# A change to a kernel

A Trainium2 kernel in raw Bass. Each change is traced through the code before it is run; then its result is given, and at the end why.

## The inputs

From the reference program:

~~~python
kernel_name = 'mk_decoder_postln_d1_seqx_r2_098e56'
~~~

The reference program's inputs, by name, type and shape:

~~~text
x: float32 [4, 1024, 512]
ctx_1024: float32 [4, 1024, 512]
mask_BxSxS2_ik1: int32 [4, 1024, 1024]
L0_attn_Wa: float32 [512, 16]
L0_attn_ba: float32 [16]
L0_attn_We: float32 [512, 16]
L0_attn_be: float32 [16]
L0_attn_Wi: float32 [512, 512]
L0_attn_Wo: float32 [512, 512]
L0_attn_Wv: float32 [512, 512]
L0_attn_Wout: float32 [512, 512]
L0_attn_chi: float32 [16]
L0_attn_beta_p: float32 [16]
L0_attn_iv_p: float32 [16]
L0_attn_ov_p: float32 [16]
L0_xattn_Wq: float32 [512, 512]
L0_xattn_bq: float32 [512]
L0_xattn_Wk: float32 [512, 512]
L0_xattn_bk: float32 [512]
L0_xattn_Wv: float32 [512, 512]
L0_xattn_bv: float32 [512]
L0_xattn_Wo: float32 [512, 512]
L0_xattn_bo: float32 [512]
L0_ffn_sim_matrix: float32 [512, 16]
L0_ffn_gates: float32 [16]
L0_ffn_q_proj: float32 [16, 512, 64]
L0_ffn_k_proj: float32 [16, 512, 64]
L0_ffn_v_proj: float32 [16, 512, 64]
L0_ffn_o_proj: float32 [16, 64, 512]
~~~

## The kernel

This version passes the check below. Parts that the changes do not touch are left out, as marked.

~~~python
import math
from contextlib import ExitStack
import concourse.bass as bass
from concourse import mybir
P = 128
B, S, D, H = 4, 1024, 512, 16
DH = D // H
KT = D // P
TT = S // P
CH = 512
NC_ = S // CH
PAIRS = H // 2
VW = DH + 2
EPS = 1e-5
# ... lines 15 to 20 stand in the diff
ACT = mybir.ActivationFunctionType
AX = mybir.AxisListType
F32 = mybir.dt.float32
# ... lines 24 to 27 left out
def attention_steps(masked):
    smax = lambda p: [("smax", p, h, t, c) for h in range(2) for t in range(TT) for c in range(NC_)]
    steps = [("Q", g, c) for g in range(KT) for c in range(NC_)]
    steps += [("K", 0, c) for c in range(NC_)]
    rest = [] if masked else [("EX",)] + [("AP", c) for c in range(NC_)]
# ... lines 33 to 81 stand in the diff
    ctx = ExitStack()
    with ctx:
        used = [0]
# ... lines 85 to 89 left out
        def sb(name, shape, dt=F32, at=None):
            n = wide[dt]
            for k in shape[1:]:
                n *= k
            if at is None:
                at = start + used[0]
                used[0] += -(-n // 64) * 64
                assert used[0] + 64 <= size, (name, used[0], size)
            t = nc.alloc_sbuf_tensor_at(f"{name}_{int(masked)}", shape, dt, offset=at)
            place[name] = at
            return t
        place = {}
        sem = lambda n: ctx.enter_context(nc.semaphore(f"{n}_{int(masked)}"))
        stack = sb("stack", [P, SLOTS, 4, S], F32R)
        x_hi = stack[:, 1, :, :]
        x_lo = stack[:, 2, :, :]
# ... lines 106 to 108 left out
        qk = sb("qk", [P, 4, S], F32R)
        v_ext = sb("v_ext", [P, TT, H, VW])
        w0 = sb("w0", [P, 2, KT, D], F32R)
        probs = sb("probs", [P, PRING, S])
# ... lines 113 to 122 stand in the diff
        stats = sb("stats", [P, 6])
        mv = sb("mv", [P, TT, 2])
        sd = sb("sd", [P, TT])
        rstd = sb("rstd", [P, TT])
        tmp = sb("tmp", [P, TT])
        xts = sb("xts", [P, 2, KT, P], at=place["u"])
        if masked:
            mask_q = sb("mask_q", [P, TT, S], BF16)
            mask_k = sb("mask_k", [P, TT, S], FP8)
            mstage = sb("mstage", [P, 2, CH], I32)
            eye8 = sb("eye8", [P, P], FP8)
# ... lines 134 to 142 left out
        else:
            apx = sb("apx", [P, NC_, CH])
# ... lines 145 to 154 left out
        psum = lambda n, shape: ctx.enter_context(nc.psum_tensor(f"{n}_{int(masked)}", shape, F32))
        work = [psum(f"work{b}", [P, CH]) for b in range(2)]
        scores = [psum(f"scores{b}", [P, S]) for b in range(2)]
        acc = psum("acc", [P, NC_, CH])
        const_in = sem("const_in")
        turn_sem = sem("turn_sem")
        setup = sem("setup")
        apart = sem("apart")
        work_full = [sem(f"work_full{b}") for b in range(2)]
        work_free = [sem(f"work_free{b}") for b in range(2)]
        stage_full = [sem(f"stage_full{b}") for b in range(2)]
        stage_free = sem("stage_free")
        chunk_ready = sem("chunk_ready")
        proj_done = sem("proj_done")
        group_split = sem("group_split")
        ones_set = sem("ones_set")
        stacked = [sem(f"stacked{s}") for s in range(SLOTS)]
        mrow_ready = sem("mrow_ready")
        mrow_in = [sem(f"mrow_in{s}") for s in range(SLOTS)]
        st_full = sem("st_full")
# ... lines 175 to 180 stand in the diff
        res_ready = sem("res_ready")
        ct_split = sem("ct_split")
        out_done = sem("out_done")
# ... lines 184 to 190 left out
        if masked:
# ... lines 192 to 194 left out
            maskk_ready = sem("maskk_ready")
# ... lines 196 to 198 left out
        else:
            gate_sum = sem("gate_sum")
            gate_exp = sem("gate_exp")
# ... lines 202 to 208 stand in the diff
        chunks += [("wv", 0), ("wv", 1), ("wo", 0), ("wo", 1)]
        NCH = len(chunks)
        chunk_no = {c: n for n, c in enumerate(chunks)}
        upto = lambda what: max(n for n, c in enumerate(chunks) if c[0] == what) + 1
        projections = ("wq", "wk", "wv", "wo")
# ... lines 214 to 220 stand in the diff
            n = use_no[step]
            eng.wait_ge(work_full[n % 2], i * PER + n // 2 + 1)
            return work[n % 2], work_free[n % 2]
        def alone(eng):
            eng.sem_inc(apart, 1)
        block = ctx.enter_context(nc.Block(f"layer{int(masked)}"))
        @block.sync
        def _(sp):
            consts = [(eye, io["eye"]), (neg_eye, io["neg_eye"]), (sel_den, io["sel_den"])]
# ... lines 230 to 238 left out
            else:
                sp.dma_start(sel_ap[:, :, :], io["sel_ap"]).then_inc(const_in, 16)
                sp.dma_start(wsm_raw[:, :, 0:H], io["wa"].rearrange("(k p) h -> p k h", p=P)).then_inc(const_in, 16)
                sp.dma_start(wsm_raw[:, :, H:2 * H], io["we"].rearrange("(k p) h -> p k h", p=P)).then_inc(const_in, 16)
                sp.dma_start(bsm[:, 0:H], io["ba"].partition_broadcast(P)).then_inc(const_in, 16)
                sp.dma_start(bsm[:, H:2 * H], io["be"].partition_broadcast(P)).then_inc(const_in, 16)
# ... lines 245 to 257 left out
            sp.wait_ge(setup, 3)
            with sp.Fori(0, B) as i:
                def load_chunk(n):
                    what, k = chunks[n]
                    sp.wait_ge(stage_free, 1 + i * NCH + max(n - 1, 0))
# ... lines 263 to 281 left out
                def stack_pair(p):
                    s = p % SLOTS
                    sp.wait_ge(group_split, i * KT + p // 2 + 1)
                    alone(sp)
                    if p >= SLOTS:
                        sp.wait_ge(st_full, 1 + i * H * TT + 2 * TT * (p - SLOTS + 1))
                    elif p > 0:
                        sp.wait_ge(proj_done, 1 + i * 4 + 3)
# ... lines 290 to 301 stand in the diff
                    sp.dma_start(stack[3 * DH:3 * DH + 1, p % SLOTS, 0:2, :].bitcast(F32),
                                 mrow[:, :].bitcast(F32)).then_inc(mrow_in[p % SLOTS], 16)
                for n in range(chunk_no[("wk", 0)]):
                    load_chunk(n)
                if masked:
                    load_masks(io["mask_q"], 0)
                for n in range(chunk_no[("wk", 0)], before_group0):
                    load_chunk(n)
                stack_pair(0)
                for n in range(before_group0, NCH - 2):
                    load_chunk(n)
# ... lines 313 to 322 stand in the diff
                        stack_pair(p + 2)
                    if p + 1 < PAIRS and p > 0:
                        max_row(p + 1)
                    if p == 5:
                        sp.wait_ge(group_split, i * KT + KT)
                        alone(sp)
# ... lines 329 to 331 left out
        def _(pool):
# ... lines 333 to 345 left out
            pool.drain().then_inc(setup, 1)
            with pool.Fori(0, B) as i:
                def split_chunk(n):
                    what, k = chunks[n]
                    hi, lo = chunk_parts(what, k)
                    if what == "x" and k == 0:
                        pool.wait_ge(st_full, 1 + i * H * TT)
# ... lines 353 to 365 stand in the diff
                    split(stage[:, n % 2, :], hi, lo).then_inc(stage_free, 1)
                    pool.drain()
                    pool.engine_nop().then_inc(chunk_ready, 1)
                def split_group(g):
# ... lines 370 to 376 stand in the diff
                            pool.wait_ge(work_free[n % 2], 1 + i * PER + n // 2 + 1)
                    if g == 1:
                        for c in range(NC_):
                            n = use_no[("K", KT - 1, c)]
                            pool.wait_ge(work_free[n % 2], 1 + i * PER + n // 2 + 1)
                    if g == 0:
                        pool.wait_ge(out_done, 1 + i * TT)
                    alone(pool)
                    split(q_raw[:, g, :], qk[:, 0, :], qk[:, 1, :])
# ... lines 386 to 394 left out
                pool.wait_ge(proj_done, 1 + i * 4 + 3)
# ... lines 396 to 399 left out
                pool.engine_nop().then_inc(ones_set, 1)
# ... lines 401 to 409 left out
                        pool.tensor_tensor(y[:, t, :], y[:, t, :], bo[:, :], ALU.add)
                        pool.drain()
                    pool.engine_nop().then_inc(bo_added, 1)
# ... lines 413 to 421 stand in the diff
                    part = lambda k: qk[:, t % 4, k * D:(k + 1) * D].rearrange("p (g n) -> p g n", g=KT)
                    split(q_raw[:, :, t * P:(t + 1) * P], part(0), part(1)).then_inc(ct_split, 1)
                    pool.drain()
        @block.tensor
        def _(pe):
            pe.wait_ge(setup, 3)
            pe.wait_ge(const_in, 16 * (7 if masked else 27))
            with pe.Fori(0, B) as i:
                def parts(out, hi_l, lo_l, hi_r, lo_r):
                    for k in range(KT):
                        for n, (a, b) in enumerate(((hi_l, hi_r), (hi_l, lo_r), (lo_l, hi_r))):
                            last = pe.matmul(out, a(k), b(k), start=(k == 0 and n == 0),
                                             stop=(k == KT - 1 and n == 2))
# ... lines 435 to 491 stand in the diff
                                     lambda k: x_hi[:, k, c * CH:(c + 1) * CH],
                                     lambda k: x_lo[:, k, c * CH:(c + 1) * CH])
                    elif kind == "V":
                        t = step[1]
                        if t == 0:
# ... lines 497 to 503 stand in the diff
                                         lambda k: x_lo[:, k, t * P:(t + 1) * P],
                                         lambda k: wsm[:, 0, k, :], lambda k: wsm[:, 1, k, :])
                    elif kind == "AP":
                        pe.wait_ge(gate_ready, i + 1)
                        for t in range(TT // NC_):
                            last = pe.matmul(bank[0:H, t * P:(t + 1) * P],
                                             gate[:, step[1] * (TT // NC_) + t, 0:H], eye[:, :],
                                             start=True, stop=True)
                    elif kind == "smax":
                        _, p, h, t, c = step
                        if h == 0 and t == 0 and c == 0:
                            smax_ready(p)
                        s = p % SLOTS
                        last = pe.matmul(bank[:, :], stack[0:3 * DH, s, h, t * P:(t + 1) * P],
                                         stack[0:3 * DH, s, 2 + h, c * CH:(c + 1) * CH], start=True, stop=True)
                    elif kind == "mneg":
                        pe.wait_ge(mm_ready, i * PAIRS + step[1] + 1)
                        last = pe.matmul(bank[0:2 * TT, 0:P], mm[:, :], neg_eye[:, :], start=True, stop=True)
                    elif kind == "apx":
                        _, p, c = step
                        pe.wait_ge(ap_ready, (i + 1) * NC_)
# ... lines 525 to 533 stand in the diff
                            for t in range(TT):
                                last = pe.matmul(bank[a:a + DH, h // 4:h // 4 + 1], v_ext[:, t, h, 0:DH],
                                                 ones[:, :], start=(t == 0), stop=(t == TT - 1))
                    elif kind == "RZ":
                        pe.wait_ge(vm_ready, i + 1)
                        pe.wait_ge(chunk_ready, i * NCH + upto("wo"))
                        last = parts(bank[:, :], lambda k: vm[:, 0, k, :], lambda k: vm[:, 1, k, :],
                                     lambda k: w0[:, 0, k, :], lambda k: w0[:, 1, k, :])
                    elif kind == "out":
                        t = step[1]
                        if t == 0:
                            pe.wait_ge(chunk_ready, i * NCH + upto("wo"))
                        pe.wait_ge(ct_split, 1 + i * TT + t + 1)
                        last = parts(bank[:, :], lambda k: qk[:, t % 4, k * P:(k + 1) * P],
                                     lambda k: qk[:, t % 4, D + k * P:D + (k + 1) * P],
                                     lambda k: w0[:, 0, k, :], lambda k: w0[:, 1, k, :])
                    elif kind == "xt":
# ... lines 551 to 553 left out
                        for k in range(KT):
                            last = pe.transpose(bank[:, k * P:(k + 1) * P], y[:, t, k * P:(k + 1) * P], eye[:, :])
                    elif kind == "pad":
                        last = pe.matmul(bank[0:2 * TT, 0:P], mm[:, :], neg_eye[:, :], start=True, stop=True)
                    last.then_inc(work_full[n % 2], 1)
                    if step in (("Q", KT - 1, NC_ - 1), ("K", KT - 1, NC_ - 1), ("V", TT - 1), ("out", TT - 1)):
                        pe.drain().then_inc(proj_done, 1)
# ... lines 561 to 563 left out
        def _(act):
# ... lines 565 to 574 left out
            with act.Fori(0, B) as i:
                for step in steps:
                    kind = step[0]
                    if kind in ("Q", "K"):
                        _, g, c = step
# ... lines 580 to 591 left out
                    elif kind == "EX":
                        act.wait_ge(gate_sum, i + 1)
                        act.activation(gate[:, :, :], gate[:, :, :], ACT.Exp, scale=-1.0).then_inc(gate_exp, 1)
                    elif kind == "AP":
                        bank, free = wait_full(act, i, step)
                        c = step[1]
                        act.activation(ap_t[0:H, c * CH:(c + 1) * CH], bank[0:H, :], ACT.Copy).then_inc(free, 1)
                        act.drain().then_inc(ap_ready, 1)
                    elif kind == "mneg":
                        bank, free = wait_full(act, i, step)
                        p = step[1]
                        if p > 0:
                            s = (p - 1) % SLOTS
                            act.wait_ge(mrow_in[s], (i * len(pair_slots[s]) + pair_slots[s].index(p - 1) + 1) * 16)
                        act.activation(mrow[:, :], bank[0:2 * TT, 0:P], ACT.Copy).then_inc(free, 1)
                        act.drain().then_inc(mrow_ready, 1)
                    elif kind == "apx":
                        bank, free = wait_full(act, i, step)
                        _, p, c = step
                        act.wait_ge(u_ready, 1 + (i * PAIRS + p) * NC_)
                        act.activation(apx[:, c, :], bank[:, :], ACT.Copy).then_inc(free, 1)
                        act.drain().then_inc(apx_ready, 1)
                    elif kind == "RZ":
                        bank, free = wait_full(act, i, step)
                        act.activation(rz[:, :], bank[:, :], ACT.Copy).then_inc(free, 1)
                        act.drain().then_inc(rz_ready, 1)
                    elif kind == "pad":
                        bank, free = wait_full(act, i, step)
# ... lines 620 to 633 stand in the diff
                            act.wait_ge(var_ready, i + 1)
                            act.activation(sd[:, :], tmp[:, :], ACT.Sqrt).then_inc(sd_ready, 1)
# ... lines 636 to 648 left out
            act.wait_ge(stored, 1 + B * 16)
            for b in range(2):
# ... lines 651 to 657 stand in the diff
                dve.memset(v_ext[:, :, :, DH:VW], 1.0)
                dve.tensor_scalar(eye8[:, :], eye[:, :], 16384.0, None, ALU.mult, saturate=False)
            else:
                dve.memset(v_ext[:, :, :, DH + 1:VW], 1.0)
# ... lines 662 to 682 left out
                for k in range(KT):
                    dve.tensor_scalar(y[:, k, :], wo_as_is[:, k, :], turn[:, 5, k:k + 1], None, ALU.mult)
                dve.drain()
                for k in range(KT):
                    dve.scalar_tensor_tensor(out=y[:, k, :], in0=wo_swapped[:, k, :], scalar=turn[:, 7, k:k + 1],
                                             in1=y[:, k, :], op0=ALU.mult, op1=ALU.add)
                dve.drain().then_inc(turn_sem, 1)
            dve.drain().then_inc(setup, 1)
            with dve.Fori(0, B) as i:
                def take_sums(p):
                    dve.wait_ge(pv_done, 1 + i * PAIRS * TT + (p + 1) * TT)
                    if p == 0:
                        for b in range(2):
                            dve.wait_ge(xt_stored[b], 1 + i * (TT // 2) * 16)
                    for c in range(NC_):
                        if masked:
                            dve.tensor_copy(u[:, c, :], acc[:, c, :]).then_inc(u_ready, 1)
                        else:
                            dve.wait_ge(apx_ready, (i * PAIRS + p) * NC_ + c + 1)
                            dve.tensor_tensor(u[:, c, :], acc[:, c, :], apx[:, c, :], ALU.mult).then_inc(u_ready, 1)
                def maxima(p):
                    if p > 0:
                        n = use_no[("mneg", p - 1)]
                        dve.wait_ge(work_full[n % 2], i * PER + n // 2 + 1)
                    alone(dve)
                    dve.drain()
                    m = mx[:, p % 2, :].rearrange("p (n c) -> p n c", c=NC_)
                    if masked:
                        dve.tensor_tensor(mm[:, :], m[:, :, 0], m[:, :, 1], ALU.max)
                        dve.drain()
                        dve.tensor_scalar(mm[:, :], mm[:, :], ABSENT, None, ALU.max).then_inc(mm_ready, 1)
                    else:
                        dve.tensor_tensor(mm[:, :], m[:, :, 0], m[:, :, 1], ALU.max).then_inc(mm_ready, 1)
                for step in steps:
                    kind = step[0]
                    if step == ("Q", 0, 0) and masked:
                        for t in range(TT):
                            for c in range(NC_):
                                n = NC_ * t + c
                                dve.wait_ge(mstage_full[n % 2], (i * NC_ * TT + n // 2 + 1) * 16)
                                dve.tensor_scalar(mask_q[:, t, c * CH:(c + 1) * CH], mstage[:, n % 2, :], 0,
                                                  MASKED, ALU.is_equal, ALU.mult).then_inc(mstage_free, 1)
                        dve.drain()
# ... lines 726 to 732 stand in the diff
                                dve.wait_ge(mstage_full[n % 2], (i * NC_ * TT + n // 2 + 1) * 16)
                                alone(dve)
                                dve.tensor_scalar(mask_k[:, t, c * CH:(c + 1) * CH], mstage[:, n % 2, :], 0,
                                                  MASKED / 16384.0, ALU.is_equal, ALU.mult, saturate=False).then_inc(mstage_free, 1)
                        dve.drain().then_inc(maskk_ready, 1)
                    if kind == "V":
                        t = step[1]
                        bank, free = wait_full(dve, i, step)
                        val = bank[:, :].rearrange("p (h d) -> p h d", h=H)
                        if masked:
                            dve.tensor_tensor(v_ext[:, t, :, 0:DH], val,
                                              bv[:, :].rearrange("p (h d) -> p h d", h=H), ALU.add).then_inc(free, 1)
                        else:
                            dve.tensor_tensor(v_ext[:, t, :, 0:DH], val,
                                              gate[:, t, H:2 * H].unsqueeze(2).to_broadcast([P, H, DH]),
                                              ALU.mult).then_inc(free, 1)
                    elif kind == "EX":
# ... lines 750 to 761 left out
                        dve.tensor_copy(v_ext[:, :, :, DH:DH + 1], gate[:, :, H:2 * H].unsqueeze(3))
                    elif kind == "smax":
                        _, p, h, t, c = step
                        bank, free = wait_full(dve, i, step)
                        j = (h * TT + t) * NC_ + c
                        if masked:
                            alone(dve)
                            dve.tensor_tensor_reduce(bank[:, :], bank[:, :], mask_q[:, t, c * CH:(c + 1) * CH],
                                                     1.0, -3e38, ALU.add, ALU.max,
# ... lines 771 to 777 stand in the diff
                        dve.tensor_scalar(vmean[:, :], bank[:, 0:KT], 1.0 / S, None, ALU.mult).then_inc(free, 1)
                        dve.drain()
                        wide_mean = vmean[:, :].unsqueeze(2).to_broadcast([P, KT, P])
                        dve.tensor_copy(vm[:, 0, :, :], wide_mean)
                        dve.drain()
# ... lines 783 to 818 stand in the diff
                        if t == 0:
                            dve.wait_ge(res_in, i * 16 + 16)
# ... lines 821 to 825 left out
                        if t == TT - 1:
# ... lines 827 to 839 left out
                            for q in range(TT):
                                dve.tensor_scalar(y[:, q, :], y[:, q, :], mv[:, q, 0:1], rstd[:, q:q + 1],
                                                  ALU.subtract, ALU.mult).then_inc(x_ready, 1)
E = 16
HD = 64
WIDE = E * HD
FK = WIDE // P
RING = 4
INV = HD ** -0.5
XC = 256
def ffn_steps():
    steps = [("LG",)] + [("proj", w, t) for w in range(6) for t in range(TT)]
# ... lines 852 to 867 left out
def expert_layer(nc, io):
    steps = ffn_steps()
    PER = len(steps) // RING
    use_no = {s: n for n, s in enumerate(steps)}
    ctx = ExitStack()
    with ctx:
# ... lines 874 to 877 left out
        def sb(name, shape, dt=F32, at=None):
            n = 4
            for k in shape[1:]:
                n *= k
            if at is None:
                at = start + used[0]
                used[0] += -(-n // 64) * 64
                assert used[0] + 64 <= size, (name, used[0], size)
            place[name] = at
            return nc.alloc_sbuf_tensor_at(f"{name}_e", shape, dt, offset=at)
        place = {}
        sem = lambda n: ctx.enter_context(nc.semaphore(f"{n}_e"))
# ... lines 890 to 898 left out
        part = sb("part", [P, HD])
# ... lines 900 to 904 left out
        eye = sb("eye", [P, P])
# ... lines 906 to 928 left out
        bank_of = [ctx.enter_context(nc.psum_tensor(f"work{b}_e", [P, CH], F32)) for b in range(RING)]
        const_in = sem("const_in")
        setup = sem("setup")
# ... lines 932 to 934 left out
        work_free = [sem(f"work_free{b}") for b in range(RING)]
# ... lines 936 to 943 left out
        proj_done = sem("proj_done")
# ... lines 945 to 968 left out
        def wait_full(eng, i, step):
            n = use_no[step]
            eng.wait_ge(work_full[n % RING], i * PER + n // RING + 1)
            return bank_of[n % RING], work_free[n % RING]
        def alone(eng):
            eng.sem_inc(apart, 1)
        block = ctx.enter_context(nc.Block("experts"))
        @block.sync
        def _(sp):
# ... lines 978 to 1010 left out
        def _(pool):
# ... lines 1012 to 1028 left out
        def _(pe):
# ... lines 1030 to 1105 left out
        def _(act):
# ... lines 1107 to 1116 left out
            with act.Fori(0, B) as i:
                for step in steps:
# ... lines 1119 to 1137 left out
                    elif kind == "score":
# ... lines 1139 to 1141 left out
                        act.activation(prob[:, qt % 2, c * CH:c * CH + keys(qt, c)], bank[:, 0:keys(qt, c)], ACT.Exp,
                                       scale=INV, bias=nmax[:, qt, 0:1], accum_out=total[:, qt, c:c + 1])\
                           .then_inc(free, 1)
                        act.drain().then_inc(prob_ready, 1)
                    elif kind == "prob_t":
                        _, qt, c = step
# ... lines 1148 to 1152 left out
                    elif kind == "mixed_t":
                        _, qt, g = step
# ... lines 1155 to 1167 left out
        def _(dve):
# ... lines 1169 to 1207 left out
            with dve.Fori(0, B) as i:
                for step in steps:
# ... lines 1210 to 1269 left out
                    elif kind == "proj":
                        _, w, t = step
                        bank, free = wait_full(dve, i, step)
                        prod = weighted[:, t % 2, :]
                        dve.tensor_tensor(prod.rearrange("p (e d) -> p e d", d=HD),
                                          bank[:, :].rearrange("p (e d) -> p e d", d=HD),
                                          rw[:, t, (w % 2) * 8:(w % 2) * 8 + 8].unsqueeze(2)
                                          .to_broadcast([P, 8, HD]), ALU.mult).then_inc(free, 1)
# ... lines 1278 to 1287 left out
                    elif kind == "score":
                        _, qt, c = step
# ... lines 1290 to 1321 left out
                    elif kind == "mixed_t":
                        _, qt, g = step
# ... lines 1324 to 1326 left out
                        dve.tensor_tensor(dst(1), bank_of[n % RING][:, :], dst(0).bitcast(F32), ALU.subtract)\
                           .then_inc(work_free[n % RING], 1)
                        dve.drain().then_inc(lo_ready, 1)
                    elif kind == "out":
# ... lines 1331 to 1337 left out
                        if t == TT - 1:
# ... lines 1339 to 1349 left out
                            dve.tensor_tensor(rstd[:, :], rstd[:, :], sd[:, :], ALU.mult)
                            dve.drain()
                            for q in range(TT):
                                dve.tensor_scalar(y[:, q, :], y[:, q, :], mv[:, q, 0:1], rstd[:, q:q + 1],
                                                  ALU.subtract, ALU.mult).then_inc(y_ready, 1)
def constants():
    import numpy as np
# ... lines 1357 to 1367 stand in the diff
    for p in range(PAIRS):
        for h in range(2):
            ap[2 * p + h, p, 64 * h:64 * h + DH + 1] = 1.0
            ap[H, p, 64 * h + DH + 1] = 1.0
    return {"eye": eye, "neg_eye": -eye, "sel_den1": sel[False], "sel_den2": sel[True], "sel_ap": ap, "sign": sign,
            "causal": np.where(np.arange(P)[None, :] > np.arange(P)[:, None], np.float32(-1e30), np.float32(0)),
            "lower": np.tril(np.ones((E, E), np.float32), -1)}
# ... lines 1375 to 1377 left out
def program(nc, ins, out):
# ... lines 1379 to 1381 left out
    attention(nc, False, dict(
        q_src=ins["x_t"], kv_src=ins["x_t"], res=ins["x"], wq=ins["L0_attn_Wi"], wk=ins["L0_attn_Wo"],
        wv=ins["L0_attn_Wv"], wo=ins["L0_attn_Wout"], wo_swapped=ins["Wout_swapped"],
# ... lines 1385 to 1387 left out
        sel_den=ins["sel_den1"], sel_ap=ins["sel_ap"], sign=ins["sign"]))
    attention(nc, True, dict(
# ... lines 1390 to 1392 left out
        sel_den=ins["sel_den2"]))
    expert_layer(nc, dict(
        src_t=x2_t, res=x2, sim=ins["L0_ffn_sim_matrix"], gates=ins["L0_ffn_gates"], wq=ins["q_proj_t"],
        wk=ins["k_proj_t"], wv=ins["v_proj_t"], wo=ins["o_proj"], out=out, eye=ins["eye"],
        causal=ins["causal"], lower=ins["lower"]))
def kernel(**inputs):
# ... lines 1399 to 1418 left out
    ins = {name: nc.dram_tensor(name, a.shape, mybir.dt.from_np(a.dtype), kind="ExternalInput").ap()
# ... lines 1420 to 1424 left out
~~~

## The check

Each version is built for the chip and then run in the instruction-level simulator with its race detector on. The run must end, and the outputs must be finite and agree with the reference within bounds. A version can fail by a data race, a semaphore race, a deadlock, NaN or inf, wrong values, a read of memory that it has not written, or a refusal by the build. The simulator fills memory that was never written with NaN and refuses most reads of bytes that still belong to an earlier tile.

## Change 1, to the kernel above

~~~diff
--- before.py
+++ after.py
@@ -15,6 +15,7 @@
 SCALE = DH ** -0.5
 MASKED = -57344.0 * 16384.0
 ABSENT = -1e8
+STACK_DMAS = 6
 SLOTS = 3
 PRING = 4
 ALU = mybir.AluOpType
@@ -33,49 +34,63 @@
     rest += [("K", g, c) for g in range(1, KT) for c in range(NC_)] + [("V", t) for t in range(TT)]
     first = smax(0)
     lead = 6
-    every = -(-len(first) // (len(rest) - lead))
+    every = -(-len(first) // (len(rest) - lead - 1))
     for n, step in enumerate(rest):
+        if n == len(rest) - 1:
+            steps += first + [("mneg", 0)]
         steps.append(step)
         if n >= lead:
             steps += first[:every]
             first = first[every:]
-    steps += first
     if masked:
         steps.append(("CS",))
-    steps.append(("mneg", 0))
+    GAPS = 4
+    ahead = [m for p in range(1, PAIRS) for m in smax(p)]
+    left = 0
+    due = []
     for p in range(PAIRS):
-        extra = [[] for _ in range(TT)]
-        if p == 0:
-            ahead = smax(1) + smax(2)
-            for kt in range(TT):
-                extra[kt] += ahead[8 * kt:8 * kt + 8]
-            extra[5].append(("mneg", 1))
-        else:
-            extra[1] += [("den", p - 1, c) for c in range(NC_)]
-            if 2 <= p + 1 < PAIRS:
-                extra[2].append(("mneg", p + 1))
-            if p + 2 < PAIRS:
-                ahead = smax(p + 2)
-                for kt in range(1, TT):
-                    extra[kt] += ahead[5 * (kt - 1):5 * kt]
-        if masked:
-            if p == 2:
-                extra[3].append(("RZ",))
-        else:
-            extra[6] += [("apx", p, c) for c in range(NC_)]
+        extra = {}
+        if p > 0:
+            extra[7] = [("den", p - 1)]
+            extra[11] = [("bc", p - 1, 0)]
+            extra[13] = [("bc", p - 1, 1)]
+        if masked and p == 2:
+            extra[15] = [("RZ",)]
+        if not masked:
+            extra[20] = [("apx", p, 0)]
+            extra[22] = [("apx", p, 1)]
         for kt in range(TT):
-            steps.append(("st", p, kt))
-            steps += extra[kt]
-        steps.append(("tail", p))
-    steps += [("den", PAIRS - 1, c) for c in range(NC_)]
+            before = (p, kt - 1) if kt else (p - 1, TT - 1)
+            work = [("st", p, kt, h) for h in range(2)] + [("pv", *before, c) for c in range(NC_)]
+            for g in range(GAPS):
+                if work[g][1] >= 0:
+                    steps.append(work[g])
+                n = GAPS * kt + g
+                steps += extra.get(n, [])
+                if due:
+                    left += 1
+                    if left >= 3:
+                        steps.append(due.pop(0))
+                        left = 0
+                rate = (0 if n < GAPS else 2 if n % 2 else 1) if p == 0 else 1
+                for _ in range(rate):
+                    if ahead:
+                        m = ahead.pop(0)
+                        steps.append(m)
+                        if m[2:] == (1, TT - 1, NC_ - 1):
+                            due.append(("mneg", m[1]))
+                            left = 0
+    assert not ahead and not due
+    steps += [("pv", PAIRS - 1, TT - 1, c) for c in range(NC_)]
+    steps += [("den", PAIRS - 1)] + [("bc", PAIRS - 1, c) for c in range(NC_)]
     steps += [("out", t) for t in range(TT)]
     steps += [("xt", t) for t in range(TT)]
-    if sum(s[0] not in ("st", "tail") for s in steps) % 2:
+    if sum(s[0] not in ("st", "pv") for s in steps) % 2:
         steps.append(("pad",))
     return steps
 def attention(nc, masked, io):
     steps = attention_steps(masked)
-    uses = [s for s in steps if s[0] not in ("st", "tail")]
+    uses = [s for s in steps if s[0] not in ("st", "pv")]
     PER = len(uses) // 2
     use_no = {s: n for n, s in enumerate(uses)}
     pair_slots = [[p for p in range(PAIRS) if p % SLOTS == s] for s in range(SLOTS)]
@@ -113,10 +128,10 @@
         w1 = sb("w1", [P, 2, KT, D], F32R, at=place["probs"])
         stage = sb("stage", [P, 2, S])
         u = sb("u", [P, NC_, CH])
-        r = sb("r", [P, CH])
+        r = sb("r", [P, TT, 2])
         eye = sb("eye", [P, P])
         neg_eye = sb("neg_eye", [P, P])
-        sel_den = sb("sel_den", [P, P])
+        sel_den = sb("sel_den", [P, 2])
         mx = sb("mx", [P, 2, 2 * TT * NC_])
         mm = sb("mm", [P, 2 * TT])
         mrow = sb("mrow", [2 * TT, P], F32R)
@@ -175,6 +190,7 @@
         p_full = sem("p_full")
         pv_done = sem("pv_done")
         u_ready = sem("u_ready")
+        r_ready = sem("r_ready")
         ctx_done = sem("ctx_done")
         mm_ready = sem("mm_ready")
         res_in = sem("res_in")
@@ -202,7 +218,7 @@
             gate_ready = sem("gate_ready")
             ap_ready = sem("ap_ready")
             apx_ready = sem("apx_ready")
-        chunks = [("wq", 0), ("wq", 1)] + [("x", k) for k in range(KT)] + [("wk", 0), ("wk", 1)]
+        chunks = [("x", k) for k in range(KT)] + [("wq", 0), ("wq", 1), ("wk", 0), ("wk", 1)]
         if masked:
             chunks += [("x2", k) for k in range(KT)]
         before_group0 = len(chunks)
@@ -214,7 +230,7 @@
         def chunk_parts(what, k):
             if what in ("x", "x2"):
                 return x_hi[:, k, :], x_lo[:, k, :]
-            w = w1 if what == "wk" else w0
+            w = w1 if what in ("wq", "wv") else w0
             half = lambda part: w[:, part, 2 * k:2 * k + 2, :].rearrange("p k n -> p (k n)")
             return half(0), half(1)
         def wait_full(eng, i, step):
@@ -290,12 +306,10 @@
                     alone(sp)
                     for h in range(2):
                         a = DH * ((2 * p + h) % 4)
-                        for j, part in enumerate((0, 1, 0)):
-                            sp.dma_start(stack[DH * j:DH * (j + 1), s, h, :].bitcast(F32),
-                                         qk[a:a + DH, part, :].bitcast(F32)).then_inc(stacked[s], 16)
-                        for j, part in enumerate((2, 2, 3)):
-                            sp.dma_start(stack[DH * j:DH * (j + 1), s, 2 + h, :].bitcast(F32),
-                                         qk[a:a + DH, part, :].bitcast(F32)).then_inc(stacked[s], 16)
+                        for j, (first, step) in enumerate(((0, 2), (1, 1), (0, 3))):
+                            sp.dma_start(stack[DH * j:DH * (j + 1), s, h:h + 3:2, :].bitcast(F32),
+                                         qk[a:a + DH, first:first + step + 1:step, :].bitcast(F32))\
+                              .then_inc(stacked[s], 16)
                 def max_row(p):
                     sp.wait_ge(mrow_ready, i * PAIRS + p + 1)
                     alone(sp)
@@ -313,10 +327,10 @@
                 if masked:
                     load_masks(io["mask_k"], NC_ * TT)
                 stack_pair(1)
+                max_row(0)
                 for n in range(NCH - 2, NCH):
                     load_chunk(n)
                 stack_pair(2)
-                max_row(0)
                 max_row(1)
                 for p in range(1, PAIRS):
                     if p + 2 < PAIRS and p > 0:
@@ -353,13 +367,13 @@
                     if what == "x2" and k == 0:
                         pool.wait_ge(proj_done, 1 + i * 4 + 1)
                     if what == "wq" and k == 0:
+                        pool.wait_ge(pv_done, 1 + i * PAIRS * TT)
+                    if what == "wk" and k == 0:
                         pool.wait_ge(proj_done, 1 + i * 4)
-                    if what == "wk" and k == 0:
-                        pool.wait_ge(pv_done, 1 + i * PAIRS * TT)
                     if what == "wv" and k == 0:
                         pool.wait_ge(proj_done, 1 + i * 4 + 1)
                     if what == "wo" and k == 0:
-                        pool.wait_ge(proj_done, 1 + i * 4 + 3)
+                        pool.wait_ge(proj_done, 1 + i * 4 + 2)
                     nth = [m for m in range(NCH) if m % 2 == n % 2].index(n) + 1
                     pool.wait_ge(stage_full[n % 2], (i * (NCH // 2) + nth) * 16)
                     alone(pool)
@@ -370,7 +384,7 @@
                     if g > 0:
                         for p in (2 * g - 2, 2 * g - 1):
                             s = p % SLOTS
-                            pool.wait_ge(stacked[s], (i * len(pair_slots[s]) + pair_slots[s].index(p) + 1) * 12 * 16)
+                            pool.wait_ge(stacked[s], (i * len(pair_slots[s]) + pair_slots[s].index(p) + 1) * STACK_DMAS * 16)
                     else:
                         for step in [("Q", 0, c) for c in range(NC_)] + [("K", 0, c) for c in range(NC_)]:
                             n = use_no[step]
@@ -413,9 +427,9 @@
                 for t in range(TT):
                     if t == 0:
                         for s in range(SLOTS):
-                            pool.wait_ge(stacked[s], (i + 1) * len(pair_slots[s]) * 12 * 16)
+                            pool.wait_ge(stacked[s], (i + 1) * len(pair_slots[s]) * STACK_DMAS * 16)
                     if t % (TT // NC_) == 0:
-                        pool.wait_ge(ctx_done, i * PAIRS * NC_ + (PAIRS - 1) * NC_ + t // (TT // NC_) + 1)
+                        pool.wait_ge(ctx_done, i * NC_ + t // (TT // NC_) + 1)
                     if t >= 4:
                         pool.wait_ge(out_done, 1 + i * TT + t - 3)
                     alone(pool)
@@ -435,57 +449,57 @@
                     return last
                 def smax_ready(p):
                     s = p % SLOTS
-                    pe.wait_ge(stacked[s], (i * len(pair_slots[s]) + pair_slots[s].index(p) + 1) * 12 * 16)
-                def pv(p, kt):
-                    for h in range(2):
-                        pe.wait_ge(p_full, i * H * TT + 2 * (p * TT + kt) + h + 1)
-                    if kt == 0:
-                        pe.wait_ge(u_ready, 1 + (i * PAIRS + p) * NC_)
-                    for c in range(NC_):
+                    pe.wait_ge(stacked[s], (i * len(pair_slots[s]) + pair_slots[s].index(p) + 1) * STACK_DMAS * 16)
+                for step in steps:
+                    kind = step[0]
+                    if kind == "st":
+                        _, p, kt, h = step
+                        s = p % SLOTS
+                        if kt == 0 and h == 0:
+                            pe.wait_ge(mrow_in[s], (i * len(pair_slots[s]) + pair_slots[s].index(p) + 1) * 16)
+                            if p == 1:
+                                pe.wait_ge(ones_set, i + 1)
+                            if p == 0 and masked:
+                                pe.wait_ge(maskk_ready, i + 1)
+                        n = 2 * (p * TT + kt) + h
+                        if n >= 2:
+                            pe.wait_ge(p_full, i * H * TT + n - 1)
+                        for c in range(NC_):
+                            last = pe.matmul(scores[n % 2][:, c * CH:(c + 1) * CH],
+                                             stack[0:3 * DH + 1, s, 2 + h, kt * P:(kt + 1) * P],
+                                             stack[0:3 * DH + 1, s, h, c * CH:(c + 1) * CH],
+                                             start=True, stop=not masked)
+                            if masked:
+                                last = pe.matmul(scores[n % 2][:, c * CH:(c + 1) * CH], eye8[:, :],
+                                                 mask_k[:, kt, c * CH:(c + 1) * CH], start=False, stop=True)
+                        last.then_inc(st_full, 1)
+                        continue
+                    if step in (("CS",), ("pv", 0, 0, 0)):
+                        for t in (TT - 2, TT - 1):
+                            n = use_no[("V", t)]
+                            pe.wait_ge(work_free[n % 2], 1 + i * PER + n // 2 + 1)
+                    if kind == "pv":
+                        _, p, kt, c = step
+                        if c == 0:
+                            pe.wait_ge(p_full, i * H * TT + 2 * (p * TT + kt) + 2)
+                            if kt == 0:
+                                pe.wait_ge(u_ready, 1 + (i * PAIRS + p) * NC_)
                         for h in range(2):
                             n = 2 * (p * TT + kt) + h
                             last = pe.matmul(acc[64 * h:64 * h + VW, c, :], v_ext[:, kt, 2 * p + h, :],
                                              probs[:, n % PRING, c * CH:(c + 1) * CH],
                                              start=(kt == 0), stop=(kt == TT - 1), skip_group_check=True)
-                    last.then_inc(pv_done, 1)
-                for step in steps:
-                    kind = step[0]
-                    if kind == "st":
-                        _, p, kt = step
-                        s = p % SLOTS
-                        if kt == 0:
-                            pe.wait_ge(mrow_in[s], (i * len(pair_slots[s]) + pair_slots[s].index(p) + 1) * 16)
-                            if p == 1:
-                                pe.wait_ge(ones_set, i + 1)
-                            if p == 0 and masked:
-                                pe.wait_ge(maskk_ready, i + 1)
-                        for h in range(2):
-                            n = 2 * (p * TT + kt) + h
-                            if n >= 2:
-                                pe.wait_ge(p_full, i * H * TT + n - 1)
-                            for c in range(NC_):
-                                last = pe.matmul(scores[n % 2][:, c * CH:(c + 1) * CH],
-                                                 stack[0:3 * DH + 1, s, 2 + h, kt * P:(kt + 1) * P],
-                                                 stack[0:3 * DH + 1, s, h, c * CH:(c + 1) * CH],
-                                                 start=True, stop=not masked)
-                                if masked:
-                                    last = pe.matmul(scores[n % 2][:, c * CH:(c + 1) * CH], eye8[:, :],
-                                                     mask_k[:, kt, c * CH:(c + 1) * CH], start=False, stop=True)
-                            last.then_inc(st_full, 1)
-                        if kt > 0:
-                            pv(p, kt - 1)
-                        continue
-                    if kind == "tail":
-                        pv(step[1], TT - 1)
+                        if c == NC_ - 1:
+                            last.then_inc(pv_done, 1)
                         continue
                     n = use_no[step]
                     bank = work[n % 2]
                     pe.wait_ge(work_free[n % 2], 1 + i * PER + n // 2)
                     if kind in ("Q", "K"):
                         _, g, c = step
-                        w = w0 if kind == "Q" else w1
+                        w = w1 if kind == "Q" else w0
                         if g == 0 and c == 0:
-                            pe.wait_ge(chunk_ready, i * NCH + (upto("x") if kind == "Q" else
+                            pe.wait_ge(chunk_ready, i * NCH + (upto("wq") if kind == "Q" else
                                                                before_group0))
                         last = parts(bank[:, :], lambda k: w[:, 0, k, g * P:(g + 1) * P],
                                      lambda k: w[:, 1, k, g * P:(g + 1) * P],
@@ -497,7 +511,7 @@
                             pe.wait_ge(chunk_ready, i * NCH + upto("wv"))
                         last = parts(bank[:, :], lambda k: x_hi[:, k, t * P:(t + 1) * P],
                                      lambda k: x_lo[:, k, t * P:(t + 1) * P],
-                                     lambda k: w0[:, 0, k, :], lambda k: w0[:, 1, k, :])
+                                     lambda k: w1[:, 0, k, :], lambda k: w1[:, 1, k, :])
                     elif kind == "EX":
                         for t in range(TT):
                             last = parts(bank[:, t * 2 * H:(t + 1) * 2 * H], lambda k: x_hi[:, k, t * P:(t + 1) * P],
@@ -525,9 +539,20 @@
                         last = pe.matmul(bank[:, :], sel_ap[:, p, :], ap_t[:, c * CH:(c + 1) * CH],
                                          start=True, stop=True)
                     elif kind == "den":
+                        p = step[1]
+                        pe.wait_ge(u_ready, 1 + (i * PAIRS + p + 1) * NC_)
+                        for t in range(TT):
+                            at = t * P % CH
+                            last = pe.matmul(bank[:, 2 * t:2 * t + 2], u[:, t * P // CH, at:at + P], sel_den[:, :],
+                                             start=True, stop=True)
+                    elif kind == "bc":
                         _, p, c = step
-                        pe.wait_ge(u_ready, 1 + (i * PAIRS + p) * NC_ + c + 1)
-                        last = pe.matmul(bank[:, :], sel_den[:, :], u[:, c, :], start=True, stop=True)
+                        pe.wait_ge(r_ready, i * PAIRS + p + 1)
+                        for t in range(TT // NC_):
+                            for h in range(2):
+                                last = pe.matmul(bank[64 * h:64 * h + DH, t * P:(t + 1) * P],
+                                                 r[:, c * (TT // NC_) + t, h:h + 1].to_broadcast([P, DH]),
+                                                 eye[:, :], start=True, stop=True)
                     elif kind == "CS":
                         for h in range(H):
                             a = DH * (h % 4)
@@ -620,14 +645,13 @@
                         alone(act)
                         act.drain().then_inc(free, 1)
                     elif kind == "st":
-                        _, p, kt = step
-                        for h in range(2):
-                            n = 2 * (p * TT + kt) + h
-                            act.wait_ge(st_full, 1 + i * H * TT + n + 1)
-                            if n >= PRING:
-                                act.wait_ge(pv_done, 1 + i * PAIRS * TT + p * TT + kt - PRING // 2 + 1)
-                            act.activation(probs[:, n % PRING, :], scores[n % 2][:, :], ACT.Exp,
-                                           scale=SCALE).then_inc(p_full, 1)
+                        _, p, kt, h = step
+                        n = 2 * (p * TT + kt) + h
+                        act.wait_ge(st_full, 1 + i * H * TT + n + 1)
+                        if n >= PRING:
+                            act.wait_ge(pv_done, 1 + i * PAIRS * TT + p * TT + kt - PRING // 2 + 1)
+                        act.activation(probs[:, n % PRING, :], scores[n % 2][:, :], ACT.Exp,
+                                       scale=SCALE).then_inc(p_full, 1)
                     elif kind == "xt":
                         t = step[1]
                         if t == 0:
@@ -651,7 +675,7 @@
                 act.wait_ge(xt_stored[b], 1 + B * (TT // 2) * 16)
         @block.vector
         def _(dve):
-            dve.memset(acc[:, :, :], 0.0).then_inc(setup, 1)
+            dve.memset(acc[:, :, :], 1e-30 if masked else 0.0).then_inc(setup, 1)
             dve.wait_ge(const_in, 16 * (7 if masked else 27))
             if masked:
                 dve.memset(ones[:, :], 1.0)
@@ -726,7 +750,7 @@
                         dve.tensor_reduce(none[:, :], mask_q[:, :, :], AX.X, ALU.max)
                         dve.drain()
                         dve.tensor_scalar(none[:, :], none[:, :], -1.0, None, ALU.is_lt)
-                    if step == ("st", 0, 0) and masked:
+                    if step == ("st", 0, 0, 0) and masked:
                         for t in range(TT):
                             for c in range(NC_):
                                 n = NC_ * (TT + t) + c
@@ -771,7 +795,7 @@
                                                      mx[:, p % 2, j:j + 1]).then_inc(free, 1)
                         else:
                             dve.tensor_reduce(mx[:, p % 2, j:j + 1], bank[:, :], AX.X, ALU.max).then_inc(free, 1)
-                        if (h, t, c) == (1, TT - 1, NC_ - 1) and p < 2:
+                        if (h, t, c) == (1, TT - 1, NC_ - 1):
                             maxima(p)
                     elif kind == "CS":
                         bank, free = wait_full(dve, i, step)
@@ -783,36 +807,30 @@
                         dve.tensor_tensor(vm[:, 1, :, :], wide_mean, vm[:, 0, :, :].bitcast(F32), ALU.subtract)
                         dve.drain().then_inc(vm_ready, 1)
                     elif kind == "st":
-                        _, p, kt = step
-                        if kt == 0 and p > 0:
-                            take_sums(p - 1)
-                            if 2 <= p + 1 < PAIRS:
-                                maxima(p + 1)
-                        if kt == 4 and p == PAIRS - 1 and masked:
+                        if step == ("st", PAIRS - 1, 4, 0) and masked:
                             dve.wait_ge(bo_added, i + 1)
                             dve.wait_ge(rz_ready, i + 1)
                             for t in range(TT):
                                 dve.scalar_tensor_tensor(out=y[:, t, :], in0=rz[:, :], scalar=none[:, t:t + 1],
                                                          in1=y[:, t, :], op0=ALU.mult, op1=ALU.add)
-                    elif kind == "tail" and step[1] == PAIRS - 1:
-                        take_sums(PAIRS - 1)
+                    elif kind == "pv":
+                        if step[2:] == (TT - 1, NC_ - 1):
+                            take_sums(step[1])
                     elif kind == "den":
+                        bank, free = wait_full(dve, i, step)
+                        dve.reciprocal(r[:, :, :].rearrange("p t h -> p (t h)"), bank[:, 0:2 * TT]).then_inc(free, 1)
+                        dve.drain().then_inc(r_ready, 1)
+                    elif kind == "bc":
                         _, p, c = step
                         bank, free = wait_full(dve, i, step)
-                        alone(dve)
-                        dve.drain()
-                        if masked:
-                            dve.tensor_scalar(r[:, :], bank[:, :], 1e-30, None, ALU.max).then_inc(free, 1)
-                            dve.drain()
-                            dve.reciprocal(r[:, :], r[:, :])
-                        else:
-                            dve.reciprocal(r[:, :], bank[:, :]).then_inc(free, 1)
-                        dve.drain()
                         for h in range(2):
                             a = DH * ((2 * p + h) % 4)
                             last = dve.tensor_tensor(q_raw[a:a + DH, p // 2, c * CH:(c + 1) * CH],
-                                                     u[64 * h:64 * h + DH, c, :], r[64 * h:64 * h + DH, :], ALU.mult)
-                        dve.drain().then_inc(ctx_done, 1)
+                                                     u[64 * h:64 * h + DH, c, :], bank[64 * h:64 * h + DH, :],
+                                                     ALU.mult)
+                        last.then_inc(free, 1)
+                        if p == PAIRS - 1:
+                            dve.drain().then_inc(ctx_done, 1)
                     elif kind == "out":
                         t = step[1]
                         bank, free = wait_full(dve, i, step)
@@ -1357,11 +1375,10 @@
     eye = np.eye(P, dtype=np.float32)
     sel = {}
     for masked in (False, True):
-        m = np.zeros((P, P), np.float32)
+        m = np.zeros((P, 2), np.float32)
         for h in range(2):
-            m[64 * h + DH, 64 * h:64 * h + 64] = 1.0
-            if not masked:
-                m[64 * h + DH + 1, 64 * h:64 * h + 64] = 1.0
+            m[64 * h + DH, h] = 1.0
+            m[64 * h + DH + (2 if masked else 1), h] = 1.0
         sel[masked] = m
     sign = np.where(np.arange(P) % DH < DH // 2, 1.0, -1.0).astype(np.float32).reshape(P, 1)
     ap = np.zeros((H + 1, PAIRS, P), np.float32)
~~~

### Trace

1. Hunks in order.
- `STACK_DMAS = 6`: new count for `stacked`.
- `attention_steps`: `mneg 0` moves before the last V; `st` splits per head, `pv` per chunk; `den` per pair and `bc` per chunk are new; `smax` is spread over 32 gaps per pair.
- `r` becomes [P, 8, 2], `sel_den` [P, 2]; new semaphore `r_ready`.
- `chunks`: x first, then wq, wk. wq and wv go to `w1` (aliased onto `probs`), wk and wo to `w0`.
- `stack_pair`: six two-row DMAs; `max_row(0)` moves earlier.
- Pool waits for wq, wk, wo; the `stacked` and `ctx_done` counts.
- TensorE: `st`, `pv`, a V wait, weight swaps, `den` and `bc` matmuls.
- ScalarE `st` per head.
- VectorE: `acc` seed, `maxima` for every pair, `take_sums` at the last `pv`, `den` reciprocal into `r`, `bc` multiply.
- `constants`: new `sel_den`.

2. Step list. Masked: `rest` has 14 steps, `every` = ceil(32/7) = 5, and n = 6..12 place 35 ≥ 32. Unmasked: 17 steps, `every` = ceil(32/10) = 4. Pair 0 has gaps 4..31 with rates 1 and 2 alternating, 42 `smax` in all. Pair 1's 32nd falls at gap 25, and `mneg 1` at gap 28, before `st(1,0,0)`. The remaining 224 − 42 = 182 run at one per gap. Pair 2's last 22 end at gap 21 of p = 1, so `mneg 2` comes at gap 24. Pair 7 finishes at gap 21 of p = 6. The assert holds and every `mneg p` precedes `st(p,0,0)`.

3. Stack DMAs. Destination `h:h + 3:2` gives rows h and h+2. Sources: (0,2) gives `0:3:2` = rows 0,2; (1,1) gives `1:3:1` = rows 1,2; (0,3) gives `0:4:3` = rows 0,3. The old Q parts (0,1,0) and K parts (2,2,3) are reproduced. Two heads × three DMAs = 6, matching `STACK_DMAS` in all three waits.

4. Deadlock in `smax`? `smax(3)` starts at gap 22 of p = 1. `stack_pair(3)` waits `st_full` for pair 0 (complete) and `group_split` 2, issued after `max_row(1)`, whose `mneg 1` lies in p = 0. `smax(2)` starts at gap 26 of p = 0 and needs `stack_pair(2)`: slot 2 waits `proj_done` 3, `group_split` 2 and the wo loads, none of which depends on p = 0 steps, except that in the masked layer SP first loads `mask_k`, which waits for VectorE's `mask_k` conversions at `st(0,0,0)`; those wait only `mstage_full`. `max_row(0)` needs `mneg 0`, which precedes V7. SP reaches it after `stack_pair(1)`, which waits for V7, and TensorE needs only the wv chunks for V7, already loaded. No cycle forms. Pool's call order for `split_chunk` and `split_group` is left out.

5. Weight buffers. wq into `w1` waits `pv_done` for the previous batch's last `pv`, so `probs` is no longer read. wk into `w0` waits the previous `out` (`1 + i * 4`). wv into `w1` waits for Q done; wo into `w0` waits for K done (`+ 2`). Does the first Exp write `probs` while V still reads `w1`? `st(0,0,0)` waits `mrow_in`, from `max_row(0)`, issued after `stack_pair(1)` and its `proj_done >= 1 + i * 4 + 3`. That closes it. The Q wait `upto("wq")` = 6 covers x and wq.

6. `v_ext` reads. `CS` and `pv(0,0,0)` now wait `work_free` for V6 and V7, whose VectorE writes carry `then_inc(free, 1)`. The earlier V writes are covered by TensorE's bank waits.

7. `p_full` and `pv_done`. `pv(p,kt,0)` waits 2(p·8+kt)+2, both heads' Exp. `st(p,kt+1,h)` precedes it but waits only n−1. ScalarE for n ≥ 4 waits on tile index − 2, placed earlier on TensorE. `pv_done` still counts one per tile. `pv(1,0,0)` waits `u_ready` ≥ 3 for i = 0, the two copies of `take_sums(0)` over the initial 1. In the unmasked layer `apx(p)` at gaps 20 and 22 precedes the `take_sums(p)` it feeds.

8. `den` values. Output [128 queries, 2] contracts all 128 partitions of `u`. Masked rows chosen are 32 and 34 (96 and 98). `pv` writes partitions 64h..64h+33, so row 34 keeps the 1e-30 seed: the Trainium skill, PSUM — Partial Sum Buffer, states that unwritten bytes of a zero region keep their data. The unmasked rows 32 and 33 equal the old choice. The other rows are finite and meet zeros. `bc` puts r[query, h] on partitions 64h..64h+31, output partitions start at 0 and 64, and `u` and `bank` both start at 64h. The stationary operand has a zero step; whether the builder accepts that is not shown.

9. `r` reuse. `den(p)` on TensorE follows `bc(p-1,1)`, and the reciprocal waits that `den`'s `work_full`. The same skill page states that matmuls complete in program order, so the earlier reads of `r` are done. `bc` waits `r_ready` ≥ i·8+p+1, one increment per `den`.

10. `u` reuse. Readers of `u` are `den` on TensorE and `bc` on VectorE. TensorE's reads precede `pv(p+1,7,1)`, which `take_sums(p+1)` waits on. Is the VectorE read in `bc(p,c)` ordered before the VectorE write in `take_sums(p+1)`? The old `dve.drain().then_inc(ctx_done, 1)` after each multiply is gone for p < 7. The last multiply raises `free`. `bc(0,1)` sits at gap 13 of p = 1, followed by `smax` uses at gaps 13 and 14; the second of these reuses that bank, TensorE waits `work_free`, and VectorE waits its `work_full`. That chain holds through p = 5, gap 21 of p = 6 included for `bc(5,·)`. For `bc(6,1)` in p = 7, `ahead` is empty. Unmasked: `apx(7,0)` and `apx(7,1)` follow, `apx(7,1)` takes the bank of `bc(6,1)`, and `take_sums(7)` waits `pv_done` later, so the chain closes. Masked: after `bc(6,0)` and `bc(6,1)` the next uses are `den(7)` and `bc(7,0)`, and `den(7)` itself waits for `take_sums(7)`. TensorE therefore never waits on either `free` before the last `pv`. Between them VectorE waits only `bo_added`, `rz_ready` and `pv_done`, none raised downstream of `bc(6,·)`; `rz_ready` comes from p = 2, and the waits before `bo_added` are left out. No drain stands there either. `dve.tensor_copy(u[:, c, :], acc[:, c, :])` overwrites bytes that `bc(6,c)` read, with only queue order between them. The Trainium skill, VectorE: DVE Perf Modes, warns that the per-op drain is no visibility fence for read-after-write; for write-after-read it does not say.

11. `ctx_done` and `mm`. Two increments per batch now, and Pool waits i·2+1 at t = 0 and i·2+2 at t = 4. The drain at `bc(7,0)` also covers earlier `q_raw` writes. `maxima(p)` waits `mneg(p-1)`, already issued, and keeps its drain before reading `mx`.

12. Weighing. Counts, layouts and values close. The one access left without a semaphore or drain is the masked layer's `take_sums(7)` write of `u` after the `bc(6,c)` reads, met in batch 0 of the second attention layer on every schedule. Eight `y` instructions lie between them on one queue, which may let the check accept it. The zero-step stationary operand is a lesser, earlier risk of refusal. The forecast is a data race on `u`.

Verdict before the run: it fails with a data race (chance of passing: 40 in 100).

### Result

The version failed with a data race.

~~~text
RaceCondition: Single-core race (core 0)
WRITE(u_1_5992) without proper synchronization with prior op READ(u_1_5992) which is DVE instruction #2127, but this WRITE is only synchronized with DVE instructions through #2126.
Prior Instruction I-12427 : DVE TensorTensor wait:S[work_full1_1]>=R[DVE_tmp_12421] out=[dt.float32@q_raw_1_5984_set+3072:[[4096, 32], [1, 512]]] in=[dt.float32@u_1_5992_set:[[1024, 32], [1, 512]], dt.float32@work1_1_set:[[512, 32], [1, 512]]] op=AluOpType.mult 
Current Instruction I-12449 : DVE TensorCopy wait:S[pv_done_1]>=R[DVE_tmp_12446] out=[dt.float32@u_1_5992_set:[[1024, 128], [1, 512]]] in=[dt.float32@acc_1_set:[[1024, 128], [1, 512]]]  update:S[u_ready_1]++1
~~~

## Trying a fix

Step 10 found it. The prior `TensorTensor` (#2127, `work1_1`, `q_raw_1` at 3 × 1024) is the h = 0 multiply of `bc(6,0)`; the current `TensorCopy` is chunk 0 of `take_sums(7)`, synchronized only through #2126. A `dve.drain()` at the head of `take_sums` covers every pair.

~~~diff
--- before.py
+++ after.py
@@ -715,4 +715,5 @@
             with dve.Fori(0, B) as i:
                 def take_sums(p):
+                    dve.drain()
                     dve.wait_ge(pv_done, 1 + i * PAIRS * TT + (p + 1) * TT)
                     if p == 0:
~~~

The drain stands after all four multiplies of `bc(6,0)` and `bc(6,1)` and before either copy into `u`, so both chunks are covered. It waits on no other engine and changes no semaphore count, so it brings no deadlock. The remaining risk is a fault hidden so far: later batches of the masked layer, the 1e-30 seed in the sums, or the final comparison. The unmasked layer seems to have run clean, which favours a pass. Chance of passing: 80 in 100.

The patched version passed the check.

The run confirms that the missing order was the one named and that nothing behind it failed; the version was not run on a chip. The drain cures the fault, since the multiplies finish before either copy. It adds more order than needed in earlier pairs and in the unmasked layer, where a chain already held. A drain after the masked `bc(6,1)` multiply is a narrower place, untested. The change is kept whole.

## Why change 1 failed

The message gives the rule: a VectorE write must be synchronized with an earlier VectorE read of the same bytes, and queue order alone does not count. Before the change, `dve.drain().then_inc(ctx_done, 1)` followed the multiplies of every pair; the change keeps it only under `if p == PAIRS - 1`. The Trainium skill, VectorE: DVE Perf Modes, measures the same-engine hazard for read-after-write, so harm on a chip from this write-after-read is unsettled.

The trace in hindsight. Step 10 decided it and named the pair. Its "That chain holds through p = 5" counts the pairs of `bc` and is right: `bc(5,1)` sits at gap 13 of p = 6 and `smax` runs to gap 21. One count in step 4 is false: `smax(2)` starts at gap 25 of p = 0, not 26, since gap 25 takes two `smax` steps, pair 1's 32nd and pair 2's first; the verdict does not rest on it. Step 12's doubt that the eight `y` instructions might satisfy the check is settled: they did not. The zero-step stationary operand of steps 8 and 12 was accepted by the build and is the same in the patched version, which passed. Steps 4 and 10 rested partly on left-out lines, as they stated.

To carry over. When a drain after a VectorE read is removed or made conditional, find what orders that read before the next VectorE write of the same buffer. If it is a chain through later bank uses, run it for the last trips, where the interleaved steps run out.
